# A change to a kernel

A Trainium2 kernel in Tile. Each change is traced through the code before it is run; then its result is given, and at the end why.

## The inputs

From the reference program:

~~~python
kernel_name = 'mk_cond_seq_d4_seqx_r2_1ec00c'
~~~

The reference program's inputs, by name, type and shape:

~~~text
x: float32 [8, 512, 512]
condB_dt: float32 [8]
itok_B_34_63: int32 [8]
fside_Bx16xSxS_0: float32 [8, 16, 512, 512]
itok_B_0_7: int32 [8]
condB_safetyscore: float32 [8]
mask_Bx1xSxS_bk0: bool [8, 1, 512, 512]
L0_cond_A_grid: float32 [2, 512, 512]
L0_cond_B_grid: float32 [3, 512, 512]
L1_cond_W_ada: float32 [512, 1024]
L1_cond_b_ada: float32 [1024]
L1_cond_Wq: float32 [512, 512]
L1_cond_bq: float32 [512]
L1_cond_Wk: float32 [512, 512]
L1_cond_bk: float32 [512]
L1_cond_Wv: float32 [512, 512]
L1_cond_bv: float32 [512]
L1_cond_Wo: float32 [512, 512]
L1_cond_bo: float32 [512]
L1_cond_W1: float32 [512, 2048]
L1_cond_b1: float32 [2048]
L1_cond_W2: float32 [2048, 512]
L1_cond_b2: float32 [512]
L1_cond_g2: float32 [512]
L1_cond_beta2: float32 [512]
L2_cond_Wi: float32 [8, 512, 2048]
L2_cond_bi: float32 [8, 2048]
L2_cond_Wo: float32 [8, 2048, 512]
L2_cond_bo: float32 [8, 512]
L2_cond_gamma: float32 [8, 512]
L2_cond_beta: float32 [8, 512]
L3_cond_U: float32 [512, 32]
L3_cond_V: float32 [512, 32]
L3_cond_safety_bias: float32 [512]
L3_cond_gate_w1: float32 [128, 512]
L3_cond_gate_b1: float32 [128]
L3_cond_gate_w2: float32 [1, 128]
L3_cond_gate_b2: float32 [1]
L3_cond_resp_w: float32 [512, 32]
L3_cond_resp_b: float32 [512]
~~~

## The kernel

This version passes the check below. Parts that the changes do not touch are left out, as marked.

~~~python
import math
from contextlib import ExitStack
import numpy as np
import concourse.bass as bass
import concourse.tile as tile
from concourse import mybir
from concourse.masks import make_identity
from concourse._compat import with_exitstack
F32 = mybir.dt.float32
BF16 = mybir.dt.bfloat16
I32 = mybir.dt.int32
U8 = mybir.dt.uint8
# ... lines 13 to 15 left out
PSUM = bass.MemoryType.PSUM
NB = 8
S = 512
D = 512
P = 128
R = 4
# ... lines 22 to 25 left out
KC = D // P
RK = 32
# ... lines 28 to 33 left out
def fused_kernel(ctx: ExitStack, tc: tile.TileContext, a: dict):
    nc = tc.nc
    const = ctx.enter_context(tc.tile_pool(name="const", bufs=1))
    small = ctx.enter_context(tc.tile_pool(name="small", bufs=4))
    xp = ctx.enter_context(tc.tile_pool(name="xp", bufs=1))
# ... lines 39 to 49 left out
        return xp.tile([P, R, D], F32, name=f"x{b}", tag=f"x{b % 4}", bufs=1)
    xt = {0: x_home(0)}
    wo8 = ctx.enter_context(tc.tile_pool(name="w8", bufs=1))
# ... lines 53 to 58 left out
    def layernorm(dst, src, eps, tag, pin=lambda i: i):
# ... lines 60 to 73 left out
        xp.tile([P, KC, D], F32, name=f"wada{h}", tag=f"x{2 + h}", bufs=1) for h in range(2)
# ... lines 75 to 157 left out
    io = ctx.enter_context(tc.tile_pool(name="io", bufs=1, reuse_waits="tile"))
    g2 = const.tile([P, 2, KC], F32, name="g2")
# ... lines 160 to 163 left out
    wl3 = const.tile([P, KC, RK], F32, name="wl3")
# ... lines 165 to 170 left out
def w8(pool, name):
    return pool.tile([P, KC, D], F32, name=name, tag="w8", bufs=4)
# ... lines 173 to 179 left out
):
    nc = tc.nc
    pin = tc.keep_in_program_order
# ... lines 183 to 186 left out
    def mm(out, lhsT, rhs, start, stop):
        pin(nc.tensor.matmul(out, lhsT=lhsT, rhs=rhs, start=start, stop=stop))
    with ExitStack() as ctx:
        cp = ctx.enter_context(tc.tile_pool(name="coef", bufs=1))
        gp = ctx.enter_context(tc.tile_pool(name="edge", bufs=1))
        ps = ctx.enter_context(tc.tile_pool(name="l0_ps", bufs=1, space=PSUM))
# ... lines 193 to 210 left out
        def rows_in(t, src, r=slice(0, R)):
            nc.sync.dma_start(t[:, r, :], src.rearrange("(p r) j -> p r j", r=R)[:, r, :])
        with tc.tile_pool(name="raw", bufs=1) as rp:
# ... lines 214 to 230 left out
            halves = slice(0, 2), slice(2, 4)
# ... lines 232 to 268 left out
        def add(rows, side=0, sign=0, first=False, last=False):
            for r in (0, 3, 1, 2):
                o = r + side
                turn = 1 + o // R if o in (-1, R) else 1
                mm(acc[r], zi[:, sign, turn : turn + P], rows(o % R), first, last)
# ... lines 274 to 310 left out
        tt(d, q[:, :, 1:513:511], q[:, :, 2:512:509], ALU.subtract)
# ... lines 312 to 317 left out
        ):
            coefs[m] = dram.tile([S + 2 * o, D], F32, name=f"coef_{m}")
            pin(
                nc.gpsimd.dma_start(
                    coefs[m][o : o + S, :].rearrange("(p r) j -> p r j", r=R), w
# ... lines 323 to 326 left out
            if m in "qg":
                pin(nc.gpsimd.dma_start(coefs[m][S + 1 : S + 2, :], w[P - 1 : P, R - 1, :]))
        gab = const.tile([P, R, 2, 4], F32, name="gab")
        tab = small.tile([P, R, 4], F32, name="tab", tag="tab", bufs=1)
        for i, (u, v, o) in enumerate(((ca, cb, 0), (cb, ca, 508))):
            for k, c in enumerate((u, v)):
# ... lines 333 to 340 left out
        for i, (o, w) in enumerate(((0, (-3.0, 3.0, -1.0)), (509, (1.0, -3.0, 3.0)))):
            for k in range(3):
                for dst, src in (
                    (gte[:, 1 : R + 1, i, k : k + 1], b2[:, :, o + k : o + k + 1]),
                    (gte[:, 0 : R + 2 : R + 1, i, k : k + 1], hgs[:, :, i, k : k + 1]),
                ):
                    pin(nc.gpsimd.tensor_scalar_mul(dst, src, w[k]))
        t = wp.tile([P, R, D], F32, name="t")
        tt(t, q[:, :, 2:514], q[:, :, 0:512], ALU.subtract)
# ... lines 350 to 357 left out
        tt(sgn, s2[:, 0:1], s2[:, 1:2], ALU.subtract)
# ... lines 359 to 371 left out
        for p, i in ends:
            u = [(0, 1, 2, 3), (W + 1, W, W - 1, W - 2)][i]
            v = [qe[p, :, c : c + 1] for c in u]
            tt(d[p], v[1], v[2], ALU.subtract)
            stt(v[0], d[p], 3.0, v[3], ALU.mult, ALU.add)
        te = gp.tile([N, 3, W], F32, name="te")
        tt(te, qe[:, :, 2 : W + 2], qe[:, :, 0:W], ALU.subtract)
# ... lines 379 to 386 left out
        stt(se, se, sgn, rr[:, 3, :], ALU.mult, ALU.subtract)
# ... lines 388 to 391 left out
        tt(ab[:, 1, :], ec[:, 11, :], ec[:, 10, :], ALU.subtract)
        tt(ab, ab, fe[:, 0:1, :].to_broadcast([N, 2, W + 2]), ALU.mult)
        g8 = gp.tile([N, 2, 4], F32, name="g8")
        for p, i in ends:
            cols = (slice(1, 5), slice(W - 3, W + 1))[i]
            for k in range(2):
                o = 8 * i + 4 * k
                tt(g8[p, k, :], ab[p, (k, 1 - k)[i], cols], gw[p, o : o + 4], ALU.mult)
# ... lines 400 to 403 left out
        tt(se, se, ab[:, 0, C], ALU.subtract)
        tt(se, se, ab[:, 1, C], ALU.subtract)
# ... lines 406 to 408 left out
        pe = embed(ps)
# ... lines 410 to 430 left out
        for i, k in enumerate(blocks):
# ... lines 432 to 442 left out
        for r in range(R):
            pin(
                nc.vector.tensor_scalar(
                    x[:, r, :], x[:, r, :], mv[:, r, 0:1], rs[:, r : r + 1], ALU.subtract, ALU.mult
# ... lines 447 to 450 left out
def attention_stage(
    tc, a, small, xp, xt, x_home, x1d, grid, ident, sc1, shift, io, wo8, w, rows,
    g2, mhalf, load_w, load_late,
):
    nc = tc.nc
    with ExitStack() as ctx:
        wp = ctx.enter_context(tc.tile_pool(name="aw", bufs=1, reuse_waits="tile"))
        pp = ctx.enter_context(tc.tile_pool(name="ap", bufs=2, reuse_waits="tile"))
        ps = ctx.enter_context(tc.tile_pool(name="a_ps", bufs=1, space=PSUM, reuse_waits="tile"))
        pin = tc.keep_in_program_order
        def mm(out, lhsT, rhs, start, stop):
            pin(nc.tensor.matmul(out, lhsT=lhsT, rhs=rhs, start=start, stop=stop))
        def tp(out, src):
            pin(nc.tensor.transpose(out, src, ident))
        bqk, bvc, bo = rows
        bvr = io.tile([P, KC, P], F32, name="bvr", tag="v0", bufs=2)
        def add_bv():
            pb = ps.tile([P, D], F32, name="pb", tag="m")
# ... lines 469 to 475 stand in the diff
            mask[b, r] = mu
        def mask_out(b, r):
            m = pp.tile([P, S], BF16, name=f"mk_{b}_{r}", tag=f"mk{r}", bufs=1)
            pin(nc.scalar.activation(m, mask[b, r], AF.Copy, scale=NEG))
            mask[b, r] = m
        def load_mask(b, r):
            mask_in(b, r)
            mask_out(b, r)
        def x1_in(b, c):
            tag, bufs = ("tr", 2) if b or c < 2 else (f"s{c}", 1)
# ... lines 486 to 492 stand in the diff
                pin(nc.scalar.activation(tv, trv, AF.Identity, bias=h, scale=g))
            else:
                pin(nc.vector.tensor_scalar(tv, trv, g, h, ALU.mult, ALU.add))
            x1s[b, c] = t
        def x1_back(b, r):
            tr = ps.tile([P, KC, P], F32, name=f"xb_{b}_{r}", tag="tr", bufs=2)
            for c in range(KC):
                tp(tr[:, c, :], x1s[b, c][:, r::R])
            pin(
                nc.vector.tensor_tensor(
                    xt[b][:, r, :], tr.rearrange("p c f -> p (c f)"), bo, ALU.add
                )
            )
        def block(out, lhsT, rhs):
            def half(h):
                for k in (2 * h, 2 * h + 1):
                    mm(out, lhsT(k), rhs(k), k == 0, k == KC - 1)
            return half
        def q_block(b, c, tag="m"):
            pr = ps.tile([P, S], F32, name=f"pq_{b}_{c}", tag=tag)
            half = block(
                pr, lambda k: w["Wq"][:, k, c * P : (c + 1) * P], lambda k: x1s[b, k]
# ... lines 515 to 517 left out
            t = pp.tile([P, S], F32, name=f"qt_{b}_{c}", tag="qt")
# ... lines 519 to 524 left out
            qs[b, c] = t
        def k_block(b, c, tag="m", turn=None):
            pr = ps.tile([P, S], F32, name=f"pk_{b}_{c}", tag=tag)
            for k in range(KC):
                mm(
                    pr, w["Wk"][:, k, c * P : (c + 1) * P], x1s[b, k], k == 0, k == KC - 1
                )
                if k == 1 or k == (2 if turn else 3):
                    yield
                if turn and k == 2:
                    turn(0)
                    turn(1)
            t = pp.tile([P, S], F32, name=f"kt_{b}_{c}", tag="kt")
            pin(nc.scalar.activation(t, pr, AF.Identity, bias=bqk[:, 1, c : c + 1]))
            ks[b, c] = t
            if turn:
                turn(2)
                turn(3)
        def v_block(b, m, tag="m", bufs=1):
            pr = ps.tile([P, D], F32, name=f"pv_{b}_{m}", tag=tag, bufs=bufs)
            half = block(
                pr,
                lambda k: x1s[b, k][:, m * P : (m + 1) * P],
# ... lines 548 to 551 left out
            t = io.tile([P, D], F32, name=f"v_{b}_{m}", tag=f"v{m}", bufs=2)
            pin(nc.scalar.copy(t, pr))
            vs[b, m] = t
        def o_block(b, r, tag="m"):
            o = ps.tile([P, D], F32, name=f"o_{b}_{r}", tag=tag)
            half = block(
                o, lambda k: cts[b, k][:, r * P : (r + 1) * P], lambda k: w["Wo"][:, k, :]
# ... lines 559 to 564 left out
        def gv(out, x, y, op):
            pin(nc.vector.tensor_tensor(out, x, y, op))
            gs["last"] = out[:, 0, 0:1] if len(out.shape) == 3 else out[:, 0:1]
        def coef(n, key, p):
# ... lines 569 to 574 left out
            if key == "g":
                rows = rows[2 : S + 2, :]
            elif key == "q" and p == 2:
                rows, o = rows[2 : S + 2, :], 2
            else:
                rows = rows[0:S, :]
# ... lines 581 to 603 left out
        def grid_gate(i):
            t = gs.pop("last", None)
# ... lines 606 to 608 left out
        def grid_ghosts(n):
# ... lines 610 to 624 left out
            gv(e1, e1, e2[:, 0:R, :], ALU.subtract)
            gs[n, "ghost"] = e1
        def grid_op(n, op):
# ... lines 628 to 638 left out
            elif key == "w":
                t = gs[n, "q", p]
                gv(t, gs[n, "q", p + 1], t, ALU.subtract)
            elif key in "CG":
                gv(e, e, gs.pop((n, key.lower(), p)), ALU.add)
            elif key == "+":
                gv(e[:, :, L], e[:, :, L], gs[n, "q", p][:, :, M], ALU.add)
            elif key == "-":
                gv(e[:, :, M], e[:, :, M], gs.pop((n, "q", p))[:, :, L], ALU.subtract)
            elif key == "A":
                gv(e[:, :, M], e[:, :, M], gs.pop((n, "a", p))[:, :, L], ALU.add)
            elif key == "B":
                gv(e[:, :, L], e[:, :, L], gs.pop((n, "b", p))[:, :, M], ALU.add)
# ... lines 652 to 672 left out
            elif key == "n":
# ... lines 674 to 678 left out
                for r in range(2):
                    pin(
                        nc.scalar.activation(
                            e[:, r, :], e[:, r, :], AF.Identity, bias=sh[:, r : r + 1],
                            scale=rs[:, r : r + 1],
                        )
                    )
        GRID = {
            0: "q0 q1", 1: "e0 | w0", 2: "c0 hh C0", 3: "+0", 4: "-0 g0", 5: "G0 |", 6: "a0 A0",
            7: "b0 B0", 8: "x0 q2", 9: "e1 | w1 c1", 10: "C1 +1", 11: "-1 g1", 12: "G1 s0",
            13: "a1 | A1 b1", 14: "B1 x1", 15: "n0 s1", 16: "n1",
# ... lines 690 to 711 left out
        head, h0, hT0, wi0 = {}, {}, {}, {}
        def head_load(t):
            if t == 1:
                head["x"] = w8(wo8, "x_0")
                nc.sync.dma_start(head["x"], x1d[0])
# ... lines 717 to 720 left out
        def head_stats():
            st = small.tile([P, R, 6], F32, name="h0_st", tag="h0_st", bufs=1)
            mv = small.tile([P, R, 2], F32, name="h0_mv", tag="h0_mv", bufs=1)
            for r in range(R):
                pin(nc.vector.bn_stats(st[:, r, :], head["x"][:, r, :]))
                pin(nc.vector.bn_aggr(mv[:, r, :], st[:, r, :]))
            rs = small.tile([P, R], F32, name="h0_r", tag="h0_r", bufs=1)
            pin(nc.gpsimd.tensor_scalar(rs, mv[:, :, 1], LN_EPS, None, ALU.add))
            pin(nc.gpsimd.tensor_tensor(rs, rs, mhalf, ALU.pow))
            sh = small.tile([P, R], F32, name="h0_s", tag="h0_s", bufs=1)
            pin(nc.gpsimd.tensor_tensor(sh, mv[:, :, 0], rs, ALU.mult))
            pin(nc.gpsimd.tensor_scalar(sh, sh, -1.0, None, ALU.mult))
            head["rs"], head["sh"] = rs, sh
        def head_norm(r):
            rs = head["rs"]
            h0[r] = io.tile([P, D], F32, name=f"h0_{r}", tag=f"v{r}", bufs=2)
            pin(
                nc.scalar.activation(
                    h0[r], head["x"][:, r, :], AF.Identity, bias=head["sh"][:, r : r + 1],
                    scale=rs[:, r : r + 1],
# ... lines 741 to 747 stand in the diff
            pin(
                nc.vector.tensor_scalar(
                    hT0[c], tr.rearrange("f r p -> f (r p)"), g2[:, 0, c : c + 1],
                    g2[:, 1, c : c + 1], ALU.mult, ALU.add,
                )
            )
        def grid_early(j):
            grid_sums(1, j)
            grid_loads(1, j)
        def halves(b):
            for g in (
                q_block(b, 1), k_block(b, 1), q_block(b, 2), k_block(b, 2), o_block(b - 1, 0),
                q_block(b, 3), k_block(b, 3), *(o_block(b - 1, r) for r in (1, 2, 3)),
            ):
                next(g)
                yield
                for _ in g:
                    pass
                yield
        def fill(b, t):
            n = b + 1
            jobs = []
            if b == 0:
                if t == 0:
                    homes = (("m", 1), ("tr", 2), ("tr", 2), ("ctx", 1))
                    for m in range(4):
                        jobs.append(v_block(0, m, *homes[m]))
                        jobs.append(grid_early(j) for j in (m + 3,))
                    jobs.append(grid_early(7) for _ in range(1))
                    jobs.append(mask_out(0, r) for r in (2, 3))
                elif t == 1:
                    jobs.append(add_bv() for _ in range(1))
                elif t in (2, 3, 4, 7):
                    jobs.append(x1_back(0, (2, 3, 4, 7).index(t)) for _ in range(1))
            if n == NB:
                if t == 0:
                    head["fill"] = halves(b)
                jobs.append(
                    next(head["fill"], None)
                    for _ in range({0: 2, 7: 2, 8: 2, 11: 2, 12: 2, 13: 0, 14: 2, 15: 0}.get(t, 1))
                )
            elif t in (0, 4, 8):
                jobs.append(q_block(b, t // 4 + 1))
            elif t in (1, 5, 9):
                turn = (lambda c: x1_in(n, c)) if t == 9 else None
                jobs.append(k_block(b, t // 4 + 1, turn=turn))
            elif t in (2, 3, 6, 7):
                if b:
                    jobs.append(o_block(b - 1, (2, 3, 6, 7).index(t)))
            elif t == 11:
                jobs.append(q_block(n, 0))
            elif t == 13:
                jobs.append(k_block(n, 0))
            else:
                jobs.append(v_block(n, (10, 12, 14, 15).index(t)))
            if n < NB:
                if t in (11, 12, 13, 14):
                    jobs.append(x1_back(n, t - 11) for _ in range(1))
                if t >= 12:
                    jobs.append(load_mask(n, t - 12) for _ in range(1))
            elif t == 8:
                jobs.append(head_stats() for _ in range(1))
            elif t in (10, 11):
                jobs.append(head_norm(r) for r in (2 * t - 20, 2 * t - 19))
            elif t in (13, 15):
                jobs.append(head_turn(c) for c in (t - 13, t - 12))
            for j in jobs:
                yield from j
        bias, ss, sums = {}, {}, {}
        pts, ctxs = {}, {}
        def load_bias(b, c, r):
            for u in range(2):
                hp = 2 * c + u
                bt = pp.tile([P, 2, S], F32, name=f"bt_{b}_{r}_{hp}", tag="bt", bufs=8)
                pin(
                    nc.sync.dma_start(
                        bt,
                        a["bias"][b, 2 * hp : 2 * hp + 2].rearrange("h (p r) k -> r p h k", r=R)[r],
                    )
                )
                bias[b, c, r, u] = bt
        def add_mask(b, c, r):
            for u in range(2):
                bt = bias[b, c, r, u]
                pin(
                    nc.gpsimd.tensor_tensor(
                        bt, bt, mask[b, r][:, None, :].to_broadcast([P, 2, S]), ALU.add
                    )
                )
        def scores(b, c, r):
            for i in range(4):
                s = ps.tile([P, S], F32, name=f"s_{b}_{c}_{r}_{i}", tag=f"s{i}")
                o = i * HD
                mm(
                    s, qs[b, c][o : o + HD, r * P : (r + 1) * P], ks[b, c][o : o + HD, :],
# ... lines 843 to 846 left out
        def softmax(b, c, r, u):
            bt = bias[b, c, r, u]
            for i in range(2):
                h = 2 * u + i
                mn = small.tile([P, 1], F32, name=f"mn_{b}_{c}_{r}_{h}", tag=f"mn{h}")
                pin(
                    nc.vector.tensor_tensor_reduce(
                        bt[:, i, :], ss[h], bt[:, i, :], -1.0, 3.0e38, ALU.add, ALU.min, mn
                    )
                )
                pin(
                    nc.scalar.activation(
                        bt[:, i, :], bt[:, i, :], AF.Exp, bias=mn, scale=-1.0,
                        accum_out=sums[b, c, r][:, h : h + 1],
                    )
                )
        def turned(b, c, r, u):
            bt = bias.pop((b, c, r, u))
            for i in range(2):
# ... lines 866 to 871 left out
                tr = ps.tile([P, KC, P], F32, name=f"tr_{b}_{c}_{r}_{h}", tag="tr", bufs=2)
                for k in range(KC):
                    tp(tr[:, k, :], bt[:, i, k * P : (k + 1) * P])
# ... lines 875 to 879 left out
                if i == 0 and not (u == 0 and t in early):
                    pin(nc.vector.tensor_copy(pt[:, :, r % 2, :], tr))
                else:
                    pin(nc.scalar.copy(pt[:, :, r % 2, :], tr))
        def values(b, c, g):
            if g == 0:
                ctxs[b, c] = ps.tile([P, R, P], F32, name=f"ctx_{b}_{c}", tag="ctx")
            cx = ctxs[b, c]
            p4 = [pts.pop((b, c, g, i)) for i in range(4)]
            for k in range(KC):
                for i in range(4):
                    h = 4 * c + i
                    mm(
                        cx[i * HD : (i + 1) * HD, 2 * g : 2 * g + 2, :],
                        vs[b, k][:, h * HD : (h + 1) * HD], p4[i][:, k, :, :],
                        k == 0, k == KC - 1,
                    )
        def inverse(b, c, r):
            rs = small.tile([P, 4], F32, name=f"rs_{b}_{c}_{r}", tag="rs")
            pin(nc.vector.reciprocal(rs, sums.pop((b, c, r))))
            rw = pp.tile([P, 4, HD], F32, name=f"rw_{b}_{c}_{r}", tag="rw", bufs=4)
            pin(nc.scalar.copy(rw, rs[:, :, None].to_broadcast([P, 4, HD])))
            sums["w", b, c, r] = rw
        def divide(b, c):
            rb = ps.tile([P, R, P], F32, name=f"rb_{b}_{c}", tag="tr", bufs=2)
            for r in range(R):
                tp(rb[:, r, :], sums.pop(("w", b, c, r)).rearrange("p h d -> p (h d)"))
            rbs = pp.tile([P, S], F32, name=f"rbs_{b}_{c}", tag="rbs", bufs=1)
            pin(nc.scalar.copy(rbs, rb.rearrange("f r p -> f (r p)")))
# ... lines 909 to 985 left out
def mlp_stage(tc, a, small, xp, io, wo8, x1d, ident, eidx, sigs, layernorm, rstd_of, phalf, wl3, g2, b1, first):
    nc = tc.nc
    H = 256
    NG = 4
    pin = tc.keep_in_program_order
    with ExitStack() as ctx:
        wp = ctx.enter_context(tc.tile_pool(name="fw", bufs=1, reuse_waits="tile"))
        ap = ctx.enter_context(tc.tile_pool(name="fa", bufs=2, reuse_waits="tile"))
        ps = ctx.enter_context(tc.tile_pool(name="f_ps", bufs=2, space=PSUM, reuse_waits="tile"))
        dp = ctx.enter_context(tc.tile_pool(name="x2_dram", bufs=1, space=bass.MemoryType.DRAM))
        x2d = [dp.tile([P, R, D], F32, name=f"x2d_{b}") for b in range(NB)]
        def mm(out, lhsT, rhs, start, stop):
            pin(nc.tensor.matmul(out, lhsT=lhsT, rhs=rhs, start=start, stop=stop))
        def tp(out, src, idn=ident):
            pin(nc.tensor.transpose(out, src, idn))
        def add(out, x, y, op=ALU.add):
            pin(nc.vector.tensor_tensor(out, x, y, op))
# ... lines 1003 to 1011 left out
        def square(src, other, tag):
            junk = ap.tile([n, D], F32, name=f"junk_{tag}", tag="tmp", bufs=4)
            s = small.tile([n, 1], F32, name=f"{tag}_s", tag=f"{tag}_s")
            pin(nc.vector.tensor_tensor_reduce(junk, src, other, 1.0, 0.0, ALU.mult, ALU.add, s))
# ... lines 1016 to 1023 left out
        def gs_a(i):
            qb = ap.tile([n, D], F32, name=f"qb_{i}", tag="beta", bufs=2)
            for o in (0, RK):
                pin(
                    nc.gpsimd.dma_start(
                        qb[o : o + RK, :], qm[o + i : o + i + 1, None, :].to_broadcast([1, RK, D])
# ... lines 1030 to 1032 left out
        def gs_b(i):
            qb = qbs.pop(i)
# ... lines 1035 to 1041 left out
            if i + 1 < RK:
                gs_a(i + 1)
        lr = {}
        def low_rank(part):
# ... lines 1046 to 1048 left out
            elif part == 1:
                tr = ps.tile([P, KC, n], F32, name="qtr", tag="tr")
                for c in range(KC):
                    tp(tr[:, c, :], qm[:, c * P : (c + 1) * P], ident[:n, :n])
                lr["qd"] = ap.tile([P, KC, n], F32, name="qd", tag="beta", bufs=2)
                pin(nc.vector.tensor_copy(lr["qd"], tr))
            elif part == 2:
                qd = lr["qd"]
                pg = ps.tile([RK, RK], F32, name="pg", tag="tr")
                for c in range(KC):
                    mm(pg, qd[:, c, RK:n], qd[:, c, RK:n], c == 0, c == KC - 1)
                lr["g"] = small.tile([RK, RK], F32, name="gram", tag="gram", bufs=1)
                pin(nc.vector.tensor_copy(lr["g"], pg))
            elif part == 3:
                ph = ps.tile([RK, RK], F32, name="ph", tag="tr")
                mm(ph, lr["g"], qm[0:RK, 0:RK], True, True)
                lr["h"] = small.tile([RK, RK], F32, name="hmat", tag="hmat", bufs=1)
                pin(nc.vector.tensor_copy(lr["h"], ph))
            else:
                pw = ps.tile([P, KC, RK], F32, name="pw", tag="tr")
                for c in range(KC):
                    mm(pw[:, c, :], qm[0:RK, c * P : (c + 1) * P], lr["h"], True, True)
                pin(nc.vector.tensor_copy(wl3, pw))
# ... lines 1072 to 1079 left out
        def load_first():
            nc.sync.dma_start(b2, a["b2"][None, :].to_broadcast([P, D]))
            nc.sync.dma_start(qm[0:RK, :], a["UT"])
            nc.sync.dma_start(qm[RK:n, :], a["VT"])
            nc.sync.dma_start(below, a["c_below"])
        def load_constants():
# ... lines 1086 to 1089 left out
            for r in range(R):
                nc.sync.dma_start(rw[r * RK : (r + 1) * RK, :], a["respT"])
# ... lines 1092 to 1094 left out
        def constants():
# ... lines 1096 to 1098 left out
            for r in range(R):
                pin(nc.gpsimd.memset(ones[r * RK : r * RK + 1, :], 1.0))
        NQ = 2 * NB
        wis, wos, xs, bts, tbs, wss, extra = {}, {}, {}, {}, {}, {}, {}
        wis[0], xs[0], bts[0] = first
# ... lines 1104 to 1109 left out
        def load_wi(q, g):
# ... lines 1111 to 1120 left out
            wis.setdefault(q, {})[g] = t
# ... lines 1122 to 1136 left out
        def load_extra(q):
# ... lines 1138 to 1141 left out
            for n_, bufs in (("bo_e", 1), ("gamma", 2), ("beta", 2)):
                t = ap.tile([P, D], F32, name=f"{n_}_{q}", tag=n_, bufs=bufs)
                nc.sync.dma_start(t, a[n_][one, :].to_broadcast([P, D]))
                rows.append(t)
            cols = ap.tile([P, 2, KC], F32, name=f"cols_{q}", tag="cols")
            for i, n_ in enumerate(("gamma", "beta")):
                nc.sync.dma_start(
                    cols[:, i, :], a[n_][one, :].rearrange("o (k p) -> p (o k)", p=P)
                )
            extra[q] = bi, rows, cols
        def load_x(q):
            xs[q] = w8(wo8, f"x_{q}")
            nc.sync.dma_start(xs[q], x1d[q] if q < NB else x2d[q - NB])
        def add_row(q):
            row = b2 if q < NB else extra[q][1][0]
            gadd(xs[q], xs[q], row[:, None, :].to_broadcast([P, R, D]))
        hs = {}
        def norm(q):
            h = [ap.tile([P, D], F32, name=f"h_{q}_{r}", tag="tmp", bufs=4) for r in range(R)]
            st = small.tile([P, R, 6], F32, name=f"ln1_st_{q}", tag="ln1_st")
            mv = small.tile([P, R, 2], F32, name=f"ln1_mv_{q}", tag="ln1_mv")
            for r in range(R):
                pin(nc.vector.bn_stats(st[:, r, :], xs[q][:, r, :]))
                pin(nc.vector.bn_aggr(mv[:, r, :], st[:, r, :]))
            rs = rstd_of(mv[:, :, 1], LN_EPS, R, "ln1", pin)
            sh = small.tile([P, R], F32, name=f"ln1_s_{q}", tag="ln1_s")
            pin(
                nc.vector.scalar_tensor_tensor(sh, mv[:, :, 0], -1.0, rs, ALU.mult, ALU.mult)
            )
            for r in range(R):
                pin(
                    nc.scalar.activation(
                        h[r], xs[q][:, r, :], AF.Identity, bias=sh[:, r : r + 1],
                        scale=rs[:, r : r + 1],
# ... lines 1176 to 1218 stand in the diff
            w = wis[q][g]
            A = {(i, j): quad(w, j, i) for i in range(2) for j in range(2)}
            s1, s2, s4 = (
                ap.tile([P, 2, H], F32, name=f"ws{i}_{q}_{g}", tag="ws", bufs=6) for i in (1, 2, 4)
            )
            f(s1, A[1, 0], A[1, 1])
            f(s2, s1, A[0, 0], ALU.subtract)
            def rest():
                f(A[1, 0], A[0, 0], A[1, 0], ALU.subtract)
                f(s4, A[0, 1], s2, ALU.subtract)
            if not hold:
                rest()
            wss[q, g] = {
                "A00": A[0, 0], "A01": A[0, 1], "A11": A[1, 1], "S3": A[1, 0],
                "S1": s1, "S2": s2, "S4": s4,
            }
            return rest
        L1 = (("A00", "B00"), ("A01", "B10"), ("S2", "T2"), ("S3", "T3"), ("S1", "T1"),
              ("A11", "T4"), ("S4", "B11"))
        def run(q, hooks):
            def go(s):
                for f in hooks.get(s, []):
                    f()
            func = AF.Gelu_apprx_sigmoid if q < NB else AF.Gelu
            bi = b1 if q < NB else extra[q][0]
            x = xs[q]
            acts, ss = {}, {}
            def act_quad(g, i, j):
                return acts[g][:, 2 * j : 2 * j + 2, H * i : H * i + H]
            def s13(g):
                ss[g] = io.tile([P, 2, H], F32, name=f"s_{q}_{g}", tag=f"v{g}", bufs=2)
                add(ss[g], act_quad(g, 1, 0), act_quad(g, 1, 1))
                add(act_quad(g, 1, 0), act_quad(g, 0, 0), act_quad(g, 1, 0), ALU.subtract)
            for g in range(NG):
                acts[g] = ap.tile([P, KC, D], F32, name=f"act_{q}_{g}", tag=f"act{g}", bufs=1)
                out = {
                    (i, j): acts[g][:, 2 * i : 2 * i + 2, H * j : H * j + H]
                    for i in range(2) for j in range(2)
                }
                def gelu(i):
                    for k in (2 * i, 2 * i + 1):
                        j = 4 * g + k
                        pin(
                            nc.scalar.activation(
                                acts[g][:, k, :], acts[g][:, k, :], func, bias=bi[:, j : j + 1]
                            )
                        )
                p = []
                for m, (an, bn) in enumerate(L1):
                    go(7 * g + m)
                    A, B = wss[q, g][an], tbs[q][bn]
                    u = ps.tile([P, 2, H], F32, name=f"u_{q}_{g}_{m}", tag="u", bufs=6)
# ... lines 1271 to 1277 stand in the diff
                    if m == 0:
                        u1 = ap.tile([P, 2, H], F32, name=f"u1_{q}_{g}", tag="tmp", bufs=4)
                        pin(nc.scalar.copy(u1, p[0]))
                    elif m == 1:
                        add(out[0, 0], p[1], u1)
                    elif m == 2:
                        u2 = ap.tile([P, 2, H], F32, name=f"u2_{q}_{g}", tag="tmp", bufs=4)
                        add(u2, p[2], u1)
                        if g:
                            s13(g - 1)
                    elif m == 3:
                        u3 = ap.tile([P, 2, H], F32, name=f"u3_{q}_{g}", tag="tmp", bufs=4)
                        add(u3, p[3], u2)
                    elif m == 4:
                        add(out[1, 1], p[4], u3)
                        add(u2, p[4], u2)
                    elif m == 5:
# ... lines 1295 to 1300 left out
            tvs = extra["t", q]
            def second(s, A, B, each=None):
                y = ps.tile([P, 2, H], F32, name=f"y_{q}_{s}", tag="u", bufs=6)
                for g in range(NG):
# ... lines 1305 to 1307 left out
                    for i in range(2):
                        for m in range(2):
                            mm(
                                y[:, m, :], A(g)[:, i, m * P : (m + 1) * P], B(g)[:, i, :],
# ... lines 1312 to 1319 left out
            def b(i, j):
                return lambda g: quad(wo[g], i, j)
            yu = ap.tile([P, 2, H], F32, name=f"yu_{q}", tag="yu", bufs=1)
            def t2s2(g):
                gadd(tvs[g], quad(wo[g], 1, 1), tvs[g], ALU.subtract)
                add(ss[g], ss[g], act_quad(g, 0, 0), ALU.subtract)
            def t4s4(g):
                gadd(quad(wo[g], 1, 0), quad(wo[g], 1, 0), tvs[g], ALU.subtract)
                add(act_quad(g, 0, 1), act_quad(g, 0, 1), ss[g], ALU.subtract)
            p1 = second(28, lambda g: act_quad(g, 0, 0), b(0, 0))
            pin(nc.scalar.copy(yu, p1))
# ... lines 1331 to 1348 left out
            else:
                for m in range(2):
                    y = ps.tile([P, H], F32, name=f"y_{q}_52_{m}", tag="u", bufs=6)
                    for g in range(NG):
                        if g % 2 == 0:
                            go(52 + 2 * m + g // 2)
                        for i in range(2):
                            mm(
# ... lines 1357 to 1360 left out
        def t13(q, g):
            w = wos[q][g]
            t = io.tile([P, 2, H], F32, name=f"t_{q}_{g}", tag=f"v{g}", bufs=2)
            gadd(t, quad(w, 0, 1), quad(w, 0, 0), ALU.subtract)
            gadd(quad(w, 0, 1), quad(w, 1, 1), quad(w, 0, 1), ALU.subtract)
            extra.setdefault(("t", q), {})[g] = t
        outs = {}
        def tail_norm(q, rows):
            if q not in outs:
                outs[q] = dict(
                    ft=ap.tile([P, P], F32, name=f"ft_{q}", tag="ft"), pooled=[],
                )
            v = [xs[q][:, r, :] for r in rows]
            layernorm(v, v, LN_EPS2, "ln2", pin)
        def tail_gamma(q, rows):
            gamma = extra[q][1][1]
            m = xs[q][:, rows[0] : rows[-1] + 1, :]
            pin(
                nc.vector.tensor_tensor(
# ... lines 1380 to 1385 stand in the diff
            if cs[0] == 0:
                t["sum"] = small.tile([P, KC], F32, name=f"pool_{q}_{rows[0]}", tag="pool")
                t["pooled"].append(t["sum"])
                t["ys"] = {}
            n_ = len(rows)
            for c in cs:
                tr = ps.tile([P, n_, P], F32, name=f"ytr_{q}_{rows[0]}_{c}", tag="tr")
                for i, r in enumerate(rows):
                    tp(tr[:, i, :], xs[q][:, r, c * P : (c + 1) * P])
                y = ap.tile([P, n_, P], F32, name=f"yT_{q}_{rows[0]}_{c}", tag="tmp", bufs=4)
                pin(
                    nc.scalar.activation(
                        y, tr, AF.Identity, bias=cols[:, 1, c : c + 1],
                        scale=cols[:, 0, c : c + 1], accum_out=t["sum"][:, c : c + 1],
                    )
                )
                t["ys"][c] = y
        def tail_feats(q, rows, tag="tr", bufs=2):
            ys = outs[q]["ys"]
# ... lines 1405 to 1414 stand in the diff
            pooled = outs[q]["pooled"]
            pg = ps.tile([P, 1], F32, name=f"pg_{q}", tag="tr")
            for c in range(KC):
                mm(pg, gw1[:, c, :], pooled[0][:, c : c + 1], c == 0, c == KC - 1)
            h1 = small.tile([P, 1], F32, name=f"h1_{q}", tag="h1")
            pin(nc.vector.tensor_scalar(h1, pg, 1.0 / S, gb1, ALU.mult, ALU.add))
            pin(nc.vector.tensor_scalar(h1, h1, 0.0, None, ALU.max))
            outs[q]["h1"] = h1
        def strength(q, also=None):
            pz = ps.tile([P, 1], F32, name=f"pz_{q}", tag="tr")
            mm(pz, gw2, outs[q]["h1"], True, True)
            if also:
                also(*range(R))
            st = small.tile([P, 1], F32, name=f"st_{q}", tag="st")
            pin(nc.scalar.activation(st, pz, AF.Sigmoid, bias=gb2))
            add(st, st, sigs[:, q - NB : q - NB + 1], ALU.mult)
            outs[q]["st"] = st
        def add_beta(q):
            x, st, beta = xs[q], outs[q]["st"], extra[q][1][2]
            pin(nc.vector.scalar_tensor_tensor(beta, rb, st, beta, ALU.mult, ALU.add))
            gadd(x, x, beta[:, None, :].to_broadcast([P, R, D]))
        def tail_sum(q, r):
            ft, m = outs[q]["ft"], slice(r * RK, (r + 1) * RK)
            po = outs[q]["po", r] = ps.tile(
                [P, D], F32, name=f"po_{q}_{r}", tag="u", bufs=6
            )
            mm(po, ft[m, :], rw[m, :], True, True)
        def tail_add(q, r):
            x, t = xs[q], outs[q]
# ... lines 1444 to 1455 left out
        def last_row(m, y):
            x, r, t = xs[q15], 2 + m, outs[q15]
            gamma, beta = extra[q15][1][1:]
            o = x[:, r, 0:H]
# ... lines 1460 to 1465 left out
            def scaled():
                pin(
                    nc.vector.tensor_scalar(
                        x[:, r, :], x[:, r, :], mv[:, 0:1], rs, ALU.subtract, ALU.mult
# ... lines 1470 to 1474 left out
            z["tr"] = [
                ps.tile([P, 2, 2, P], F32, name=f"ytr_{q15}_2_{c}", tag="tr") for c in range(2)
# ... lines 1477 to 1479 left out
            for k in range(R):
                po = t["po", k] = ps.tile([P, D], F32, name=f"po_{q15}_{k}", tag="u", bufs=6)
                mm(po, ones[k * RK : (k + 1) * RK, :], rb[k * RK : (k + 1) * RK, :], True, False)
            scaled()
            last_turn(1)
            pg = ps.tile([P, 1], F32, name=f"pg_{q15}", tag="u", bufs=6)
            for c in range(KC):
                mm(pg, gw1[:, c, :], t["pooled"][0][:, c : c + 1], c == 0, False)
            cols, ys = extra[q15][2], []
            pool = small.tile([P, KC], F32, name="z_pool", tag="pool")
            for c in range(KC):
                v = ap.tile([P, 2, P], F32, name=f"yT_{q15}_2_{c}", tag="tmp", bufs=4)
                pin(
                    nc.scalar.activation(
                        v, z["tr"][c // 2][:, c % 2, :, :], AF.Identity, bias=cols[:, 1, c : c + 1],
                        scale=cols[:, 0, c : c + 1], accum_out=pool[:, c : c + 1],
                    )
                )
                ys.append(v)
            tail_gamma(q15, range(R))
            add(x, x, beta[:, None, :].to_broadcast([P, R, D]))
            pf = ps.tile([P, P], F32, name=f"pf_{q15}_2", tag="u", bufs=6)
            for c in range(KC):
                for i in range(2):
                    r = 2 + i
                    mm(
                        pf[r * RK : (r + 1) * RK, :], wl3[:, c, :], ys[c][:, i, :],
                        c == 0, c == KC - 1,
                    )
                mm(pg, gw1[:, c, :], pool[:, c : c + 1], False, c == KC - 1)
            h1 = small.tile([P, 1], F32, name=f"h1_{q15}", tag="h1")
            pin(nc.scalar.activation(h1, pg, AF.Relu, bias=gb1, scale=1.0 / S))
            pin(nc.scalar.copy(t["ft"][2 * RK :, :], pf[2 * RK :, :]))
            t["h1"] = h1
            def response(*rows):
                for r in rows:
                    m = slice(r * RK, (r + 1) * RK)
                    mm(t["po", r], t["ft"][m, :], rw[m, :], False, True)
# ... lines 1518 to 1527 left out
        def last_turn(m):
            for c in range(KC):
                tp(
                    z["tr"][c // 2][:, c % 2, m, :],
                    xs[q15][:, 2 + m, c * P : (c + 1) * P],
                )
        def at(hooks, s, f, *args):
            hooks.setdefault(s, []).append(lambda: f(*args))
# ... lines 1536 to 1539 left out
        gadd(g, tbs[0]["T4"](1)[:, 0:1], tbs[0]["T4"](1)[:, 0:1])
        w_quads(0, 1, gadd)
        for q in range(NQ):
            hooks = {}
            nx = q + 1 if q + 1 < NQ else None
            at(hooks, 0, load_wo, q)
            if nx:
                if nx >= NB:
                    at(hooks, 45, load_extra, nx)
                at(hooks, 2, load_x, nx)
                for g in range(NG):
                    at(hooks, 7 * (g + 1), load_wi, nx, g)
            if 1 <= q <= NB:
                at(hooks, 4, lambda q=q: nc.sync.dma_start(x2d[q - 1], xs[q - 1]))
            at(hooks, 2 if q else 26, add_row, q)
            at(hooks, 7, w_quads, q, 2, gadd)
            at(hooks, 14, w_quads, q, 3, gadd)
            for g in range(NG):
# ... lines 1558 to 1566 stand in the diff
            if q < NB:
                for i, s in enumerate((4, 18, 30, 53) if q else (18, 24, 30, 53)):
                    at(hooks, s, gs_b, 4 * q + i)
            if q == 0:
                at(hooks, 8, gs_a, 0)
                at(hooks, 10, load_constants)
                at(hooks, 38, constants)
            if q == NB:
                for i, s in enumerate((5, 11, 14, 16, 20)):
                    at(hooks, s, low_rank, i)
            elif q > NB:
# ... lines 1578 to 1585 stand in the diff
                at(hooks, 41, strength, o)
                at(hooks, 42, add_beta, o)
                for r in range(R):
                    at(hooks, 45, tail_sum, o, r)
                    at(hooks, (47, 48, 49, 51)[r], tail_add, o, r)
            if q == NQ - 1:
                half = range(0, 2)
                at(hooks, 49, tail_norm, q, half)
                for c in range(KC):
                    at(hooks, (51, 52, 53, 53)[c], tail_turn, q, half, [c])
            run(q, hooks)
def shape_constants():
    half = D // 2
    f = np.exp(np.arange(half, dtype=np.float32) * np.float32(-math.log(10000.0) / (half - 1)))
    sel = np.zeros((2 * RK, RK, 2 * RK), np.float32)
    below = np.zeros((2 * RK, RK), np.float32)
    for i in range(RK):
        sel[i, i, :RK] = 1.0
        sel[RK + i, i, RK:] = 1.0
        below[i + 1 : RK, i] = -1.0
        below[RK + i + 1 :, i] = -1.0
# ... lines 1607 to 1614 left out
def lay_out(i):
    def columns(v):
        return v.reshape(-1, P).T
    x, A, B = i["x"], i["L0_cond_A_grid"], i["L0_cond_B_grid"]
    sides = []
    for A_, B_ in ((A, B), (A[:, ::-1], B[:, ::-1])):
        sides.append(np.concatenate([A_[0, :3], B_[0, :4], B_[2, :3], A_[1, :1], B_[1, :1]]))
    arrays = {
# ... lines 1623 to 1625 left out
        "bias": i["fside_Bx16xSxS_0"],
        "eidx": i["itok_B_0_7"],
        "safety": i["condB_safetyscore"],
        "mask": i["mask_Bx1xSxS_bk0"],
        "A": A,
        "B": B,
        "edge_f": np.concatenate([x[:, :4], x[:, : S - 5 : -1]]),
# ... lines 1633 to 1638 left out
        "g2": columns(i["L1_cond_g2"]),
# ... lines 1640 to 1660 left out
def kernel(**inputs):
# ... lines 1662 to 1665 left out
    aps = {
        n: nc.dram_tensor(f"in_{n}", v.shape, mybir.dt.from_np(v.dtype), kind="ExternalInput").ap()
        for n, v in arrays.items()
    }
    aps["out"] = nc.dram_tensor("out_0", (NB, S, D), F32, kind="ExternalOutput").ap()
# ... lines 1671 to 1674 left out
~~~

## The check

Each version is built for the chip and then run in the instruction-level simulator with its race detector on. The run must end, and the outputs must be finite and agree with the reference within bounds. A version can fail by a data race, a semaphore race, a deadlock, NaN or inf, wrong values, a read of memory that it has not written, or a refusal by the build. The simulator fills memory that was never written with NaN and refuses most reads of bytes that still belong to an earlier tile. Tile gives a tile its slot at its first write; tiles of one tag take their slots in the order in which the code first writes them, while other ready work may be reordered; a deadlock over slots is found when the kernel is built. The race detector takes semaphore waits and drains, with what follows from them, as order. Queue order serves between TensorE's matmuls and transposes, except in the row-tile case below; on another engine it does not order a compute instruction's write after an earlier compute instruction's read, whatever the distance. It also counts as data races, when nothing orders them, two engines on one PSUM bank and 32-partition quadrant, reads included; two matmuls from different row tiles of one tiling mode into one bank and quadrant; and two Pool instructions in which different Q7 cores both read or both write the same 16 partitions, the cores being counted from each operand's start partition. A wait on an engine's compute instruction covers its earlier compute instructions. Most reads of SBUF or PSUM bytes last written under another tensor's name are refused, padding included.

## Change 1, to the kernel above

~~~diff
--- before.py
+++ after.py
@@ -469,7 +469,7 @@
             for k in range(KC):
                 mm(pb, bvr[:, k, :], w["Wo"][:, k, :], k == 0, k == KC - 1)
             pin(nc.vector.tensor_tensor(bo, pb, bo, ALU.add))
-        mask, x1s, qs, ks, vs, cts = {}, {}, {}, {}, {}, {}
+        mask, x1s, x1t, qs, ks, vs, cts = {}, {}, {}, {}, {}, {}, {}
         def mask_in(b, r):
             mu = pp.tile([P, S], U8, name=f"mu_{b}_{r}", tag="mu", bufs=2)
             pin(nc.sync.dma_start(mu, a["mask"][b, 0].rearrange("(p r) k -> r p k", r=R)[r]))
@@ -486,7 +486,9 @@
             tr = ps.tile([P, R, P], F32, name=f"xtr_{b}_{c}", tag=tag, bufs=bufs)
             for r in range(R):
                 tp(tr[:, r, :], xt[b][:, r, c * P : (c + 1) * P])
-            t = io.tile([P, S], F32, name=f"x1_{b}_{c}", tag="x1", bufs=4)
+            if c % 2 == 0:
+                x1t[b] = io.tile([P, 2, S], F32, name=f"x1_{b}_{c}", tag="x1", bufs=2)
+            t = x1t[b][:, c % 2, :]
             tv, trv = t.rearrange("f (p r) -> f p r", r=R), tr.rearrange("f r p -> f p r")
             g, h = sc1[:, c, b : b + 1], shift[:, c, b : b + 1]
             if c % 2:
@@ -741,7 +743,9 @@
                 )
             )
         def head_turn(c):
-            hT0[c] = io.tile([P, S], F32, name=f"hT0_{c}", tag="x1", bufs=4)
+            if c % 2 == 0:
+                head["hT"] = io.tile([P, 2, S], F32, name=f"hT0_{c}", tag="x1", bufs=2)
+            hT0[c] = head["hT"][:, c % 2, :]
             tr = ps.tile([P, R, P], F32, name=f"h0tr_{c}", tag="m")
             for r in range(R):
                 tp(tr[:, r, :], h0[r][:, c * P : (c + 1) * P])
@@ -1176,43 +1180,75 @@
                     )
                 )
             hs[q] = h
-        def turn(q, c):
-            t = io.tile([P, S], F32, name=f"bt_{q}_{c}", tag="x1", bufs=4)
-            tr = ps.tile([P, R, P], F32, name=f"btr_{q}_{c}", tag="tr")
-            for r in range(R):
-                src = hs[q][r] if q < NB else xs[q][:, r, :]
-                tp(tr[:, r, :], src[:, c * P : (c + 1) * P])
-            trv = tr.rearrange("f r p -> f (r p)")
-            if q < NB:
-                pin(
-                    nc.scalar.activation(
-                        t, trv, AF.Identity, bias=g2[:, 1, c : c + 1], scale=g2[:, 0, c : c + 1]
-                    )
-                )
-            else:
-                pin(nc.scalar.copy(t, trv))
-            bts.setdefault(q, {})[c] = t
+        blks = {}
+        def rows32(q, r, src):
+            if r == 0:
+                blks[q] = w8(wo8, f"tt_{q}").rearrange("p k d -> p (k d)").rearrange(
+                    "p (b r j) -> p b r j", r=R, j=RK
+                )
+            pin(
+                nc.vector.transpose(
+                    blks[q][:, :, r, :], src.rearrange("p (b j) -> p b j", j=RK)
+                )
+            )
+        def spread(q):
+            src = blks.pop(q).rearrange("p (c m) r j -> p c m (r j)", m=4)
+            t = []
+            for h in range(2):
+                t.append(io.tile([P, 2, 4, R * RK], F32, name=f"bt_{q}_{h}", tag="x1", bufs=2))
+                for o in range(4):
+                    for m in range(4):
+                        eng = nc.scalar if m % 2 else nc.sync
+                        pin(
+                            eng.dma_start(
+                                t[h][m * RK : (m + 1) * RK, :, o, :],
+                                src[o * RK : (o + 1) * RK, 2 * h : 2 * h + 2, m, :],
+                            )
+                        )
+            return t
+        def chunk(t, c):
+            return t[c // 2][:, c % 2, :, :]
+        def by_rows(t, c):
+            return chunk(t, c).rearrange("p o (r j) -> p r o j", r=R)
+        bt = {}
+        def turn(q):
+            bt[q] = spread(q)
+            bts[q] = {c: by_rows(bt[q], c) for c in range(KC)}
+        def scale(q, c):
+            v = chunk(bt[q], c)
+            pin(
+                nc.scalar.activation(
+                    v, v, AF.Identity, bias=g2[:, 1, c : c + 1], scale=g2[:, 0, c : c + 1]
+                )
+            )
+        def as_rows(t, like):
+            halves = [t[:, k, :] for k in range(2)]
+            if len(like.shape) == 4:
+                return [h.rearrange("p (r o j) -> p r o j", r=2, j=RK) for h in halves]
+            return halves
         def b_quads(q, hold=False):
             def b(i, k, j):
-                return bts[q][2 * i + k][:, H * j : H * j + H]
+                v = bts[q][2 * i + k]
+                return v[:, 2 * j : 2 * j + 2, :, :] if len(v.shape) == 4 else v[:, H * j : H * j + H]
             t1, t2, t4 = (
-                ap.tile([P, 2, H], F32, name=f"tb{i}_{q}", tag=f"tb{i}", bufs=1) for i in range(3)
+                as_rows(ap.tile([P, 2, H], F32, name=f"tb{i}_{q}", tag=f"tb{i}", bufs=1), b(0, 0, 0))
+                for i in range(3)
             )
             for k in range(2):
-                add(t1[:, k, :], b(0, k, 1), b(0, k, 0), ALU.subtract)
-                add(t2[:, k, :], b(1, k, 1), t1[:, k, :], ALU.subtract)
+                add(t1[k], b(0, k, 1), b(0, k, 0), ALU.subtract)
+                add(t2[k], b(1, k, 1), t1[k], ALU.subtract)
             def rest():
                 for k in range(2):
                     add(b(0, k, 1), b(1, k, 1), b(0, k, 1), ALU.subtract)
                 for k in range(2):
-                    add(t4[:, k, :], b(1, k, 0), t2[:, k, :], ALU.subtract)
+                    add(t4[k], b(1, k, 0), t2[k], ALU.subtract)
             if not hold:
                 rest()
             tbs[q] = {
                 "B00": lambda k: b(0, k, 0), "B10": lambda k: b(1, k, 0),
                 "B11": lambda k: b(1, k, 1), "T3": lambda k: b(0, k, 1),
-                "T1": lambda k: t1[:, k, :], "T2": lambda k: t2[:, k, :],
-                "T4": lambda k: t4[:, k, :],
+                "T1": lambda k: t1[k], "T2": lambda k: t2[k],
+                "T4": lambda k: t4[k],
             }
             return rest
         def w_quads(q, g, f, hold=False):
@@ -1271,7 +1307,7 @@
                     for i in range(2):
                         for k in range(2):
                             mm(
-                                u[:, i, :], A[:, k, i * P : (i + 1) * P], B(k),
+                                as_rows(u, B(k))[i], A[:, k, i * P : (i + 1) * P], B(k),
                                 i == 0 and k == 0, i == 1 and k == 1,
                             )
                     p.append(u)
@@ -1380,6 +1416,23 @@
                     m, m, gamma[:, None, :].to_broadcast([P, len(rows), D]), ALU.mult
                 )
             )
+        def tail_spread(q):
+            t = spread(q)
+            outs[q]["raw"] = t
+        def tail_scale(q, c):
+            cols, t = extra[q][2], outs[q]
+            if c == 0:
+                t["sum"] = small.tile([P, KC], F32, name=f"pool_{q}", tag="pool")
+                t["pooled"].append(t["sum"])
+                t["ys"] = {}
+            v = chunk(t["raw"], c)
+            pin(
+                nc.scalar.activation(
+                    v, v, AF.Identity, bias=cols[:, 1, c : c + 1],
+                    scale=cols[:, 0, c : c + 1], accum_out=t["sum"][:, c : c + 1],
+                )
+            )
+            t["ys"][c] = by_rows(t["raw"], c)
         def tail_turn(q, rows, cs):
             cols = extra[q][2]
             t = outs[q]
@@ -1405,10 +1458,10 @@
             pf = ps.tile([P, P], F32, name=f"pf_{q}_{rows[0]}", tag=tag, bufs=bufs)
             for c in range(KC):
                 for i, r in enumerate(rows):
-                    mm(
-                        pf[r * RK : (r + 1) * RK, :], wl3[:, c, :], ys[c][:, i, :],
-                        c == 0, c == KC - 1,
-                    )
+                    o, y = pf[r * RK : (r + 1) * RK, :], ys[c][:, i]
+                    if len(y.shape) == 3:
+                        o = o.rearrange("f (o j) -> f o j", j=RK)
+                    mm(o, wl3[:, c, :], y, c == 0, c == KC - 1)
             m = slice(rows[0] * RK, (rows[-1] + 1) * RK)
             pin(nc.vector.tensor_copy(outs[q]["ft"][m, :], pf[m, :]))
         def gate(q):
@@ -1558,9 +1611,15 @@
                 at(hooks, 18 + 2 * g, t13, q, g)
             if nx:
                 if nx < NB:
-                    at(hooks, 33, norm, nx)
-                for c in range(KC):
-                    at(hooks, 41 + 2 * c, turn, nx, c)
+                    at(hooks, 29, norm, nx)
+                for r in range(R):
+                    at(hooks, 34 + r, lambda r=r, n=nx: rows32(
+                        n, r, hs[n][r] if n < NB else xs[n][:, r, :]
+                    ))
+                at(hooks, 38 if q <= NB else 40, turn, nx)
+                if nx < NB:
+                    for c in range(KC):
+                        at(hooks, 45 + c, scale, nx, c)
                 at(hooks, 50, b_quads, nx)
                 at(hooks, 46, w_quads, nx, 0, gadd)
                 at(hooks, 50, w_quads, nx, 1, gadd)
@@ -1578,8 +1637,11 @@
                 every = range(R)
                 o = q - 1
                 at(hooks, 8, tail_norm, o, every)
+                for r in range(R):
+                    at(hooks, 14 + 2 * r, lambda r=r, o=o: rows32(o, r, xs[o][:, r, :]))
+                at(hooks, 28, tail_spread, o)
                 for c in range(KC):
-                    at(hooks, 29 + 2 * c, tail_turn, o, every, [c])
+                    at(hooks, 34 + c, tail_scale, o, c)
                 at(hooks, 37, tail_gamma, o, every)
                 at(hooks, 38, tail_feats, o, every)
                 at(hooks, 39, gate, o)
~~~

### Trace

1. The diff, hunk by hunk.
- Adds dict `x1t`.
- `x1_in`: tag `x1` goes from 4 tiles [P, S] to 2 tiles [P, 2, S], and `t` is a half.
- `head_turn`: the same pairing for `hT0`.
- `turn` is replaced by `rows32` (DVE transpose into a new `tt_{q}` tile, tag `w8`), `spread` (32 DMAs into two `x1` tiles), `scale` and views. `b_quads` gets lists and 4-D views.
- `run`: matmul output through `as_rows`.
- New `tail_spread` and `tail_scale`.
- `tail_feats`: output view `f (o j)`.
- Schedule: `norm` moves from hook 33 to 29, `rows32` goes to 34..37, `turn` to 38 or 40, `scale` to 45..48.
- Tail: `rows32` at 14, 16, 18, 20, `tail_spread` at 28, `tail_scale` at 34..37.

2. The `x1` pairing in attention. Bytes are equal: 4 x 2 KiB against 2 x 4 KiB. Does the new pair 0 need a slot while the old one still has later reads? In `k_block` with `turn`, `turn(0)` and `turn(1)` run after the matmul of k = 2. Old pair 0 (chunks 0, 1) is last read at k = 1. `turn(2)` and `turn(3)` follow k = 3. The pairs are therefore released before the instruction that needs them, in TensorE program order.

3. `head_turn` runs at t = 13 (c = 0, 1) and t = 15 (c = 2, 3). Are the `x1s[7, k]` readers finished? `halves(7)` has ten generators of two `next` calls. Counts are 2 at t = 0, 8 through t = 6, 10 at 7, 12 at 8, 13 at 9, 14 at 10. Generator seven, `k_block(7, 3)`, ends at call 14, so at t = 10. Closed.

4. Index algebra of the new turn. The DVE transpose works in 32x32 blocks only, as the Trainium skill's VectorE page says. So `blks[32o+a, b, r, j]` = src row 32o+j, column 32b+a. `spread` puts this at partition 32m+a, chunk c, block o, with b = 4c+m: feature 128c+32m+a, which is the old feature partition. `by_rows` orders (r, o, j), flat 128r+32o+j, equal to the old `f (r p)`. `v[:, 2j:2j+2]` is 2x4x32 = 256 columns. `as_rows` gives r=2, o=4, j=32 on 256 elements. Values agree. The DMAs take partitions from dim 0 in contiguous ranges, so that rule is met.

5. `b_quads(0)`: `hT0[c]` has a two-entry shape, so `as_rows` returns plain halves, and `tbs[0]["T4"](1)[:, 0:1]` is valid. `tail_feats` for q = 15 with [P, n_, P] tiles takes the two-entry branch. Both fit.

6. `x1` in the MLP. `tail_spread` at 28 takes both slots. The last readers of `bts[q]` are the L1 matmuls, the last at step 7*3+6 = 27. `tail_feats` reads at 38 and `turn` for q > NB comes at 40, so the reuse follows the last read in order.

7. `w8`, four slots. At q = 9: x_8, x_9, x_10 (hook 2) and `tt_8` (hook 14) make four. `tt_8` is freed by the DMAs at 28, then `tt_10` comes at 34, again four. Slots come from a free pool, so no live x is needed. The hidden `load_wo` could hold more of this tag; its lines are left out, and nothing is concluded from them.

8. `xs[nx]` is read raw by `rows32` at 34..37, before `add_row` at hook 2 of the next q. `rows32(o)` at 14..20 follows `tail_norm` at 8 and precedes `tail_gamma` at 37. `tail_scale` multiplies by gamma, adds beta and sums over all 512 elements, as four row groups did before. The data order is kept.

9. The moved `norm`. It allocates `h` as four tiles: `ap.tile([P, D], ..., tag="tmp", bufs=4) for r in range(R)`. All four slots of `tmp` are filled by the ACT writes at hook 29. Their only readers are `rows32(n, r, hs[n][r])` at hooks 34, 35, 36, 37, pinned on VectorE. Does anything take a `tmp` tile between 29 and 34?

10. The printed list for q < NB is `(4, 18, 30, 53) if q else (18, 24, 30, 53)` with `gs_b`. So `gs_b` runs at 30 for q = 0..7. `square` has `junk = ap.tile([n, D], ..., tag="tmp", bufs=4)`, written by `pin(nc.vector.tensor_tensor_reduce(junk, ...))`. Most of the body of `gs_b` is left out (1035 to 1041). It takes the broadcast row `qb` loaded by `gs_a`, and `square(src, other, tag)` is the printed dot product over D for the n rows, which that orthogonalisation step needs. The call itself is not printed.

11. With that call, q = 0 goes so. Hook 29: h_1_0..h_1_3 occupy tmp slots 0..3. Hook 30: `junk` needs a fifth tile. The first free slot comes after the transpose of h_1_0 at hook 34. That transpose is pinned on VectorE after the `tensor_tensor_reduce` of hook 30. The reduce waits for the slot, and the slot waits for an instruction behind the reduce in the kept order. This is a cycle. In the old schedule `norm` at 33 came after the `gs_b` of 30, and the last `turn` at 47 came before the one at 53, so no junk fell inside the window.

12. Can reordering save it? First writes of one tag follow code order, so `junk` cannot go ahead of `h`; both VectorE instructions are pinned, so the transpose cannot go ahead of `junk`. The question stays only with the unprinted call.

13. Remaining operands. Matmul views have three free dims, and the adds too; the VectorE operand page names three 3-D patterns for tensor-tensor, which fits if partitions are not counted. The transpose moves fp32 in SBUF over [P, 16, 32]; the Trainium skill does not say whether the builder takes this shape. PSUM tiles are unchanged in bank use.

14. Weighing: data order, `x1` and `w8` hold. The `tmp` cycle is met on every schedule from q = 0 on and is found when the kernel is built, conditional on `gs_b` calling `square`, which its purpose makes likely. A deadlock over slots is the expected result, with a build refusal over the transpose shape as a lesser risk.

Verdict before the run: it deadlocks (chance of passing: 13 in 100).

### Result

The version deadlocked.

~~~text
DeadlockException: Deadlock detected!
Tile wo_1_0_12170 (needed by I-12171, InstDMACopy from kernel.py::176) is waiting for a slot of tag 'wo0' of pool 'fw' (bufs=1); all of that tag's slots are held by wo_0_0_11577.
Tile wo_1_1_12172 (needed by I-12173, InstDMACopy from kernel.py::176) is waiting for a slot of tag 'wo1' of pool 'fw' (bufs=1); all of that tag's slots are held by wo_0_1_11579.
Tile wo_1_2_12174 (needed by I-12175, InstDMACopy from kernel.py::176) is waiting for a slot of tag 'wo2' of pool 'fw' (bufs=1); all of that tag's slots are held by wo_0_2_11581.
Tile wo_1_3_12176 (needed by I-12177, InstDMACopy from kernel.py::176) is waiting for a slot of tag 'wo3' of pool 'fw' (bufs=1); all of that tag's slots are held by wo_0_3_11583.
Tile wi_2_0_12251 (needed by I-12252, InstDMACopy from kernel.py::174) is waiting for a slot of tag 'x0' of pool 'xp' (bufs=1); all of that tag's slots are held by wi_1_0_11638.
Tile wi_2_1_12314 (needed by I-12315, InstDMACopy from kernel.py::174) is waiting for a slot of tag 'x1' of pool 'xp' (bufs=1); all of that tag's slots are held by wi_1_1_11714.
Tile wi_2_2_12401 (needed by I-12402, InstDMACopy from kernel.py::174) is waiting for a slot of tag 'x2' of pool 'xp' (bufs=1); all of that tag's slots are held by wi_1_2_11801.
Tile wi_2_3_12464 (needed by I-12465, InstDMACopy from kernel.py::174) is waiting for a slot of tag 'x3' of pool 'xp' (bufs=1); all of that tag's slots are held by wi_1_3_11883.
Tile junk_gn_11917 (needed by I-11919, InstCustomDveAnt from kernel.py::1019) is waiting for a slot of tag 'tmp' of pool 'fa' (bufs=4); all of that tag's slots are held by h_1_0_11889, h_1_1_11890, h_1_2_11891, h_1_3_11892.
If the tiles on a line above must be live at the same time, raise bufs= for their tag or give some of them another tag.
  line 1733, in kernel: with tile.TileContext(nc) as tc:
~~~

## Trying a fix

Steps 9 to 11 found it: `junk_gn_11917` is the fifth `tmp` tile, and h_1_0 to h_1_3 hold all four slots. The `wo` and `wi` lines only queue behind it. `norm` must follow hook 30's `gs_b`; hook 33 still precedes `rows32`.

~~~diff
--- before.py
+++ after.py
@@ -1612,5 +1612,5 @@
             if nx:
                 if nx < NB:
-                    at(hooks, 29, norm, nx)
+                    at(hooks, 33, norm, nx)
                 for r in range(R):
                     at(hooks, 34 + r, lambda r=r, n=nx: rows32(
~~~

The four `h` tiles are now taken at 33 and released by the transposes at 34 to 37, inside the span of 33 to 47 that the passing kernel had, so no `gs_b` falls between. `w8` peaks at four tiles, and `x1` is reused after its last L1 reads. The deadlock hid everything in the simulator: the block transpose over a strided view, the spread DMAs and the three-dimension operands remain the risk. Passing is likelier than not. Chance of passing: 66 in 100.

The patched version passed the check.

The run confirms that keeping `gs_b` out of the life of the four `h` tiles ends the deadlock; the patched version was not run on a chip. The patch cures the fault for the check. It gives up only the earlier `norm` at hook 29 and keeps the new turn. "`norm` must follow hook 30's `gs_b`" is too strong: while `tmp` has four slots the `h` tiles need only not span a `gs_b` or the first write of any other `tmp` tile, and the message names a higher `bufs=` or another tag as other ways out. No run tested each of the change's other hunks singly.

## Why change 1 failed

The rule that decides the case is that tiles of a tag are first written in code order, so a tile beyond `bufs=4` needs an earlier one released. The slot count and the `pin` calls are in the code; the ordering rule is in the statement of the check.

On a chip. The build stops while the instructions are being ordered, so no program exists and nothing reaches a chip.

The trace in hindsight. The verdict of a deadlock was right. Steps 9 to 11 decided it. Steps 10 and 11 rested on the unprinted `square` call; the junk tile's name in the message supports it, since it matches `junk_{tag}`.

Step 8 is too wide: "`xs[nx]` is read raw by `rows32` at 34..37". For nx below 8 the code passes `hs[n][r]`; only nx from 8 to 15 reads `xs`.

Step 7 left open whether `load_wo` holds more of tag `w8`; the message puts the wo tiles in tags 'wo0' to 'wo3' of pool 'fw'. Step 13 doubted the transpose shape; the patched version keeps it and passes, so builder and simulator accept it. Its sentence "PSUM tiles are unchanged in bank use" fits only the tiles that stay: the `btr_{q}_{c}` tiles of the old `turn` are gone.

To carry over. When a change moves the first write or the last read of tiles whose tag has few slots, list every other user of that tag between the two. If such a user finds no free slot, check whether the instructions that free one are ordered after it, by the kept order of an engine or through a chain of waits.
